# A change to a kernel

A Trainium2 kernel in raw Bass. Each change is traced through the code before it is run; then its result is given, and at the end why.

## The inputs

From the reference program:

~~~python
kernel_name = 'mk_xattn_ffn_d1_seqx_r4_6f6e0c'
~~~

The reference program's inputs, by name, type and shape:

~~~text
x: float32 [8, 512, 512]
ctx_512: float32 [8, 1601, 128]
L0_xattn_Wq: float32 [512, 512]
L0_xattn_Wkv_expand: float32 [1024, 128]
L0_xattn_Wout: float32 [512, 512]
L0_ffn_router_w: float32 [4096, 512]
L0_ffn_router_b: float32 [4096]
L0_ffn_expert_w: float32 [8, 512, 512]
L0_ffn_expert_b: float32 [8, 512]
~~~

## The kernel

This version passes the check below. Parts that the changes do not touch are left out, as marked.

~~~python
from contextlib import ExitStack
import concourse.bass as bass
from concourse import mybir
ALU = mybir.AluOpType
ACT = mybir.ActivationFunctionType
F32 = mybir.dt.float32
F32R = mybir.dt.float32r
BF16 = mybir.dt.bfloat16
AX_X = mybir.AxisListType.X
P = 128
B, S, H = 8, 512, 512
NH, HD = 16, 32
KC = H // P
QB = S // P
HC = P // HD
NE, O = 8, 512
ND = NE - 1
NT = B * S // P
NB = B * KC
# ... lines 20 to 28 left out
def build(nc, x, ctxT, wqT, wkvT, woT, routerT, router_b, expertT, expert_b, out):
    ctx = ExitStack()
    with ctx:
        def sem(name):
            return ctx.enter_context(nc.semaphore(name))
# ... lines 34 to 42 left out
                if at is None:
                    at = self.at
                    self.at += (n + 31) // 32 * 32
                assert at + n <= nc.sbuf_usable_end, (name, at + n)
                return nc.alloc_sbuf_tensor_at(name, shape, dtype, offset=at)
        keep = Place(start)
        ident = keep("ident", [P, P], F32)
        c_all_at = keep.at
        c_all = keep("c_all", [P, NT, NE], F32)
        stats = keep("stats", [P, QB, 6], F32)
        moments = keep("moments", [P, QB, 2], F32)
        rstd = keep("rstd", [P, QB], F32)
        nmean = keep("nmean", [P, QB], F32)
        minus_one = keep("minus_one", [P, 1], F32)
        half = keep("half", [P, 1], F32)
        minus_half = keep("minus_half", [P, 1], F32)
        eps = keep("eps", [P, 1], F32)
        zero = keep("zero", [P, 1], F32)
        turn = keep("turn", [P, 1], F32)
        att = Place(keep.at)
        wq_h = att("wq_h", [P, KC, H], F32R)
        wq_l = att("wq_l", [P, KC, H], F32R)
        wkv_h = att("wkv_h", [P, 2 * H], F32R)
        wkv_l = att("wkv_l", [P, 2 * H], F32R)
        xt = att("xt", [P, QB, H], F32)
        xnT_h = att("xnT_h", [P, KC, S], F32R)
        xnT_l = att("xnT_l", [P, KC, S], F32R)
        ctx_raw = att("ctx_raw", [P, S], F32)
        ctx_h = att("ctx_h", [P, S], F32R)
        ctx_l = att("ctx_l", [P, S], F32R)
        early = (att.at - keep.at) // (4 * KC * O)
        v_sb = att("v_sb", [P, QB, H], F32)
        qk = att("qk", [P, 4, S], F32R)
        QH, QL, KH, KL = range(4)
        qk_st = [att(f"qk_st{i}", [P, 2, HC, S], F32R) for i in range(KC)]
        pT_at = att.at
        pT = [att(f"pT{kb}", [P, HC, S - kb * P], F32) for kb in range(QB)]
# ... lines 80 to 85 left out
        future = att("future", [P, S], F32)
        ident_r = att("ident_r", [P, P], F32R, at=c_all_at)
        mask_r = att("mask_r", [P, P], F32R, at=c_all_at + 4 * P)
        acc = att("acc", [P, HC, S - P], F32)
        o_sb = [att(f"o_sb{i}", [P, S], F32) for i in range(3)]
        prep_at = att.at
        oT_h = att("oT_h", [P, KC, S], F32R)
        oT_l = att("oT_l", [P, KC, S], F32R)
# ... lines 94 to 107 left out
        ffn = Place(keep.at)
        raw_at = ffn.at
        w_l = ffn("w_l", [P, NE, KC, O], F32R)
        w_raw = ffn("w_raw", [P, NE, KC, O], F32, at=raw_at)
        w_h = ffn("w_h", [P, NE, KC, O], F32R)
        w_h_end = ffn.at
        xb = [ffn(f"xb{i}", [P, H], F32) for i in range(2)]
        hT = [ffn(f"hT{i}", [P, 2, KC, P], F32R) for i in range(2)]
# ... lines 116 to 119 left out
        ev_b = ffn("ev_b", [P, 3, O], F32, at=hole_l)
        ev_a = ffn("ev_a", [P, 3, O], F32, at=hole_h)
        rows_e = ffn("rows_e", [P, EARLY, 2, O], F32, at=raw_at + slot * (NE + 2))
        base_e = ffn("base_e", [P, KC, O], F32, at=raw_at + slot * (NE + 2) + 8 * EARLY * O)
        rows_l = ffn("rows_l", [P, ND - EARLY, 2, O], F32, at=raw_at + slot * (NE + 5) - 4 * O)
        base_l = ffn("base_l", [P, KC, O], F32, at=free_at)
        logits_at = ffn.at
        logits = [ffn(f"logits{i}", [P, ND, O], F32) for i in range(2)]
        ev_2 = ffn("ev_2", [P, 3, O], F32, at=logits_at)
        hT += [ffn("hT2", [P, 2, KC, P], F32R, at=logits_at + 12 * O)]
        hT_h = [hT[i][:, 0] for i in range(3)]
        hT_l = [hT[i][:, 1] for i in range(3)]
        ev_first = (ev_a, ev_b, ev_2)
        tree = ffn("tree", [P, 10, O], F32)
        gap = tree[:, 5]
        second = ffn("second", [P, O], F32)
        w2 = ffn("w2", [P, O], F32)
        over = [ffn(f"over{i}", [P, O], F32) for i in range(2)]
        scrap = ffn("scrap", [P, 2, O], BF16)
        ev_c = ffn("ev_c", [P, O], F32)
        ev_d = ffn("ev_d", [P, 2, O], F32)
        junk = ffn("junk", [P, O], BF16)
        nbias = ffn("nbias", [P, 2], F32)
        tanh_sum = ffn("tanh_sum", [P, 2, NE], F32)
        th_sum = ffn("th_sum", [P, 2], F32)
        sign_sum = ffn("sign_sum", [P, 2, NE], F32)
        c_first = ffn("c_first", [P, NE], F32)
        c_taken = ffn("c_taken", [P, 2, NE], F32)
        c_diff = ffn("c_diff", [P, NE], F32)
        c_rest = ffn("c_rest", [P, 1], F32)
        x1 = nc.dram_tensor("x1", [NT * P, H], F32, kind="Internal").ap()
        lg_all = nc.dram_tensor("lg_all", [NT * P, ND * O], F32, kind="Internal").ap()
        w_fix = nc.dram_tensor("w_fix", [NE, H, O], F32, kind="Internal").ap()
        rows_neg = nc.dram_tensor("rows_neg", [NE, KC * O], F32, kind="Internal").ap()
        rows_less = nc.dram_tensor("rows_less", [ND, O], F32, kind="Internal").ap()
        rows_bias = nc.dram_tensor("rows_bias", [ND, O], F32, kind="Internal").ap()
        hT_all = nc.dram_tensor("hT_all", [NT * P, 2 * H], F32, kind="Internal").ap()
        pairs = [ctx.enter_context(nc.psum_tensor(f"pair{i}", [P, 2, 512], F32)) for i in range(2)]
        ps = [ctx.enter_context(nc.psum_tensor(f"ps{i}", [P, 512], F32)) for i in range(4, 8)]
        s_ps = pairs[0]
        e_ps = pairs[1]
        j_ps = ps[2:4]
        o_ps = ps[0]
        d_ps = ps[1]
        r_ps = d_ps[0:HC * QB, 0:P]
        last_o_ps, last_d_ps = j_ps
        l_ps = [pairs[i // 2][:, i % 2, :] for i in range(4)]
        h_ps = ps[0]
        taken_ps = [ps[1][:], ps[2][:]]
        names = """
            const_z const_one const_mask const_r wkv_in wq_in wo_in w_hi w_lo wq_lo wo_lo x_in ctx_in ln_st ln_var ln_rs ln_nm ln_nb xn_ok xT_mm xT_hi xT_lo ctx_split q_mm q_hi q_lo
            k_mm k_hi k_lo stacked0 stacked1 st_ones v_mm v_ok scores negmax turned nm_hi nm_lo rows_in shifted exps causal added pv summed
            logs recips refined o_ok o_hi o_lo wo_mm x1_ok xr_in0 xr_in1 x1_out0 x1_out1
            fw_hi fw_lo prep_in prep_ok prep_out base_in late_in fw_fix fixed fix_erows one_ok xb_in0 xb_in1 ln2_st ln2_var ln2_rs ln2_nm ln2_nb hn_ok
            hT_mm hT_hi hT_lo lg_mm lg_ok lg_first0 lg_first1 lg_first2 lg_out_a lg_out_b lg_out_c lg_in0 lg_in1 top gap_ok th_ok second_ok u_ok w2_ok count first_step c_sum c_half c_ok
            ew_hi ew_lo hT_out0 hT_out1 xe_in0 xe_in1 hT_in0 hT_in1
            y_mm acc y_out
        """.split()
        names += [f"raw{e}_in" for e in range(NE)]
        names += [f"fix{k}_in" for k in range(ND)]
        s = {n: sem(n) for n in names}
        def some(value):
            return not isinstance(value, int) or value > 0
        COUNTS = NE
        SUMS = NE - 1
        FIRSTS = (NE - 1) * 3
# ... lines 186 to 190 left out
        FIRST = 3
        FIRST_ORDER = [(0, 0), (0, 1), (1, 0), (1, 1), (0, 2), (1, 2)]
        FIRST_ORDER += [(k, i) for k in range(2, ND) for i in range(FIRST)]
# ... lines 194 to 207 left out
        def last_sum(i):
            return xr[:, i, :] if i < 2 else o_sb[i - 1][:]
        def f32(ap):
            return ap.bitcast(F32)
# ... lines 212 to 228 left out
        NORMALISED = ((2, 7), (3, 1), (3, 3), (3, 7))
        LAST_GROUP = {3: 0, 5: 1, 7: 2}
        TURNED = {6: (0, 1), 7: (2, 3)}
        OUT_BUF = (0, 1, 2, 0)
        INVERTED = 2
        REFINED = 3
        SCALED = 4
        SPLIT = {(3, 5): 0, (3, 6): 1, (0, 1): -2, (0, 6): -1}
        SPLIT_LAST = {(3, 0): 0, (3, 2): 1, (0, 1): -2, (0, 6): -1}
        ADDS = 2 * (QB - 1)
# ... lines 239 to 252 stand in the diff
        def out_block(c, v, last):
            for i, (c0, v0) in enumerate(OUT_FIRST_LAST if last else OUT_FIRST):
                chunk = (c - c0) * UNITS + v - v0
                if 0 <= chunk < KC:
                    return i, chunk
            return None
        def summed_block(c, v, last):
            step = c * UNITS + v - (0 if last else 1)
            at = out_block(step // UNITS, step % UNITS, last)
            return at[0] if at and at[1] == KC - 1 else None
        SLOTS = {"ln": QB, "ln2": 2}
        NORMED = {"ln": "xn_ok", "ln2": "hn_ok"}
        def over_batches(eng, body, epilogue):
            body(0, True, True, True)
            with eng.Fori(1, B - 2) as b:
                body(b, False, True, True)
            body(B - 2, False, True, False)
            body(B - 1, False, False, False)
# ... lines 271 to 282 left out
        block = ctx.enter_context(nc.Block())
        @block.sync
        def _(sp):
            sp.dma_start(xt[:], x[0:S, :].rearrange("(i p) h -> p i h", p=P)).then_inc(s["x_in"], 16)
# ... lines 287 to 290 left out
            def rows(n, c):
                sp.wait_ge(s["nm_hi"], n + 1)
                sp.wait_ge(s["nm_lo"], n + 1)
                for k, part in enumerate((nm_h, nm_l)):
                    row = slice(STACK + k, STACK + k + 1)
# ... lines 296 to 304 left out
            def tokens(ap, b):
                return ap[b * S:(b + 1) * S, :].rearrange("(i p) h -> p i h", p=P)
# ... lines 307 to 309 left out
            def block(ap, b, i):
                return ap[b * S + i * P:b * S + (i + 1) * P, :]
            def load_residual(b, i):
                before = (b * QB + i) // 2
                if before:
                    sp.wait_ge(s[f"x1_out{i % 2}"], before * 16)
                sp.dma_start(xr[:, i % 2, :], block(x, b, i)).then_inc(s[f"xr_in{i % 2}"], 16)
            def store_sum(b, i):
                sp.wait_ge(s["x1_ok"], b * QB + i + 1)
                sp.dma_start(block(x1, b, i), xr[:, i % 2, :]).then_inc(s[f"x1_out{i % 2}"], 16)
            def body(b, first, more, further):
                for c in range(KC):
# ... lines 322 to 329 left out
                    if not first:
                        if c == 0:
                            load_residual(b - 1, 0)
                            load_residual(b - 1, 1)
                        elif c == 1:
                            store_sum(b - 1, 0)
                            load_residual(b - 1, 2)
                        elif c == 2:
                            store_sum(b - 1, 1)
                            load_residual(b - 1, 3)
# ... lines 340 to 348 left out
                    if first and c == 1:
                        sp.wait_ge(s["prep_ok"], 3)
                        sp.dma_start(rows_less, neg_row[0:ND, :]).then_inc(s["prep_out"], 16)
                        for a in range(KC):
                            cols = slice(a * O, (a + 1) * O)
                            sp.dma_start(rows_neg[:, cols], neg_expert[0:NE, :]).then_inc(s["prep_out"], 16)
                        sp.dma_start(rows_bias, bias_row[0:ND, :]).then_inc(s["prep_out"], 16)
            def load_corrections(c):
                sp.wait_ge(s["shifted"], (NB - KC + c) * UNITS)
                rows, base, ks, done = ((rows_e, base_e, slice(0, EARLY), s["base_in"]) if c == 2 else
                                        (rows_l, base_l, slice(EARLY, ND), s["late_in"]))
                if c == 2:
                    sp.dma_start(base[:], RAW_BASE).then_inc(done, 16)
                sp.dma_start(rows[:, :, 1, :], spread(rows_less[ks, :])).then_inc(done, 16)
                sp.dma_start(rows[0:1, :, 0, :], rows_bias[ks, :].rearrange("k o -> () k o")).then_inc(done, 16)
                if c == 3:
                    sp.wait_ge(s["summed"], NB - 1)
                    sp.dma_start(base[:], RAW_BASE).then_inc(done, 16)
# ... lines 367 to 387 stand in the diff
            sp.dma_start(neg_row[0:ND, :], routerT[0, 0:1, :].broadcast_to([ND, O])).then_inc(s["prep_in"], 16)
            sp.dma_start(bias_row[0:ND, :], router_b[1:NE, :]).then_inc(s["prep_in"], 16)
            sp.dma_start(bias_base[0:ND, :], router_b[0:1, :].broadcast_to([ND, O])).then_inc(s["prep_in"], 16)
            sp.dma_start(neg_expert[0:NE, :], expertT[0, :, :]).then_inc(s["prep_in"], 16)
            stack(1, 1)
            rows(0, 0)
            stack(2, 2)
# ... lines 395 to 402 stand in the diff
                sp.dma_start(hT_all[bass.ds(t * P, P), :], flat(i)).then_inc(s[f"hT_out{i}"], 16)
            def load_turned(t, i):
                sp.dma_start(flat(i), hT_all[bass.ds(t * P, P), :]).then_inc(s[f"hT_in{i}"], 16)
            def load_sum(t, i):
                sp.dma_start(xb[i][:], x1[bass.ds(t * P, P), :]).then_inc(s[f"xe_in{i}"], 16)
            def store_logits(t, part, k, tile, a, b):
                sp.wait_ge(s["lg_ok"], t * ND + k)
                sp.dma_start(logits_of(t, a, b), tile).then_inc(s[f"lg_out_{part}"], 16)
            def load_expert(e):
                sp.dma_start(w_raw[:, e], w_fix[e].rearrange("(c p) o -> p c o", p=P)).then_inc(s[f"raw{e}_in"], 16)
            def router(t, i):
                store_turned(t, i)
                if t + 2 < NT:
                    sp.wait_ge(s["hT_mm"], t + 1)
                    load_block(t + 2, i)
                store_logits(t, "a", 3, ev_a[:], 0, 3)
# ... lines 419 to 430 stand in the diff
                        sp.dma_start(logits_of(i, a, b), ev_first[i][:, 0:b - a, :]).then_inc(s[f"lg_first{i}"], 16)
            first_three()
            for t in range(FIRST, NT - 1):
                router(t, t % 2)
                if t == FIX_EXPERT + EXPERT_FIXES:
                    sp.wait_ge(s["fixed"], EXPERT_FIXES * 16)
                    sp.dma_start(w_fix[:, 0, :], expert_b).then_inc(s["fix_erows"], 16)
            t = NT - 1
            store_turned(t, 1)
            for i in range(2):
                sp.wait_ge(s["hT_mm"], NT - 1 + i)
                load_sum(i, i)
            for i in range(2):
                sp.wait_ge(s[f"hT_out{i}"], NT // 2 * 16)
            sp.wait_ge(s["lg_mm"], t * ND)
            sp.wait_ge(s["fix_erows"], 16)
            sp.wait_ge(s["lg_out_b"], (t - FIRST) * 16)
# ... lines 448 to 473 left out
        @block.tensor
        def _(pe):
            def freed(task, k):
                for name in {"Q": ("q_hi", "q_lo"), "K": ("k_hi", "k_lo"), "V": ("v_ok",),
                             "LNT": ("xT_hi", "xT_lo"), "WO": ("x1_ok",)}[task]:
# ... lines 479 to 484 left out
            def queries(n, c, k):
# ... lines 486 to 488 left out
                cols = slice(c * P, (c + 1) * P)
                mm = three(pe, j_ps[1][:], wq_h[:, k, cols], wq_l[:, k, cols], xnT_h[:, k, :], xnT_l[:, k, :],
# ... lines 491 to 493 left out
            def keys(c, b, bank):
                if c == 0:
                    pe.wait_ge(s["ctx_split"], (b + 1) * 2)
                cols = slice(c * P, (c + 1) * P)
                three(pe, j_ps[bank][:], wkv_h[:, cols], wkv_l[:, cols], ctx_h[:], ctx_l[:], True, True)\
                    .then_inc(s["k_mm"], 1)
            def values(kb):
                rows = slice(kb * P, (kb + 1) * P)
# ... lines 502 to 504 left out
            def project_out(b, i, c, bank):
                rows = slice(i * P, (i + 1) * P)
                mm = three(pe, j_ps[bank][:], oT_h[:, c, rows], oT_l[:, c, rows], wo_h[:, c, :], wo_l[:, c, :],
                           c == 0, c == KC - 1)
                if c == KC - 1:
                    mm.then_inc(s["wo_mm"], 1)
# ... lines 511 to 528 left out
            def turn_maxima(n, c):
                pe.wait_ge(s["negmax"], (n + 1) * UNITS * 2)
                if some(n - 1):
                    pe.wait_ge(s["refined"], 2 * (n - 1))
                pe.transpose(r_ps, nmax[:, c % 2, :], ident[:]).then_inc(s["turned"], 1)
            def shifted_scores(n, c, v, final=False):
# ... lines 535 to 537 left out
                w = S - kb * P
# ... lines 539 to 545 left out
                for j in range(2):
                    hh = 2 * pair + j
                    mm = pe.matmul(dst[:, j, 0:w], qk_st[c][0:STACK + SHIFT_ROWS, 1, hh, kb * P:(kb + 1) * P],
                                   qk_st[c][0:STACK + SHIFT_ROWS, 0, hh, kb * P:S], start=True, stop=not final)
# ... lines 550 to 553 left out
            def values_of(n, c, b, kb):
                pe.wait_ge(s["causal"], n * UNITS + 2 * kb + 2)
                pe.wait_ge(s["v_ok"], b * QB + kb + 1)
                if kb == 0:
                    if some(n):
                        pe.wait_ge(s["o_ok"], n)
                for hh in range(HC):
                    h = c * HC + hh
                    mm = pe.matmul(o_ps[hh * HD:(hh + 1) * HD, kb * P:S], v_sb[:, kb, h * HD:(h + 1) * HD],
# ... lines 563 to 566 left out
            def first_sums(n, turned):
# ... lines 568 to 570 left out
                for hh in range(HC):
                    mm = pe.matmul(d_ps[hh * HD:(hh + 1) * HD, 0:P], ones[:], pT[0][:, hh, 0:P],
                                   start=True, stop=True, tile_position=(0, hh * HD), skip_group_check=True)
                mm.then_inc(s["pv"], 1)
            def other_sums(n):
                pe.wait_ge(s["added"], (n + 1) * ADDS)
                for hh in range(HC):
                    mm = pe.matmul(d_ps[hh * HD:(hh + 1) * HD, P:S], ones[:], acc[:, hh, :],
                                   start=True, stop=True, tile_position=(0, hh * HD), skip_group_check=True)
                mm.then_inc(s["summed"], 1)
            def last_group(kb):
                n, c, b = NB - 1, KC - 1, B - 1
                pe.wait_ge(s["exps"], n * UNITS + 2 * kb + 2)
                if kb == 0:
                    pe.wait_ge(s["x1_ok"], b * QB)
                    freed("Q", n)
                for hh in range(HC):
                    h = c * HC + hh
                    pe.matmul(last_o_ps[hh * HD:(hh + 1) * HD, kb * P:S], v_sb[:, kb, h * HD:(h + 1) * HD],
                              pT[kb][:, hh, :], start=(kb == 0), stop=(kb == QB - 1),
                              tile_position=(0, hh * HD), skip_group_check=True)
                for hh in range(HC):
                    mm = pe.matmul(last_d_ps[hh * HD:(hh + 1) * HD, kb * P:S], ones[:], pT[kb][:, hh, :],
                                   start=(kb == 0), stop=(kb == QB - 1), tile_position=(0, hh * HD),
                                   skip_group_check=True)
                mm.then_inc(s["summed" if kb == QB - 1 else "pv"], 1)
# ... lines 597 to 637 left out
            def body(b, first, more, further):
# ... lines 639 to 643 left out
                for c in range(KC):
                    n = b * KC + c
                    ahead = more or c == 0
                    def project(v):
                        i, chunk = out_block(c, v, last)
                        if i == 0:
                            pe.wait_ge(s["o_hi"], (b - 1) * KC + chunk + 1)
                            pe.wait_ge(s["o_lo"], (b - 1) * KC + chunk + 1)
# ... lines 652 to 695 left out
            def epilogue():
                last_group(QB - 1)
                pe.wait_ge(s["exps"], NB * UNITS)
# ... lines 699 to 705 left out
            def project_last(i, c):
                rows = slice(i * P, (i + 1) * P)
                if i == 0:
                    pe.wait_ge(s["o_hi"], (B - 1) * KC + c + 1)
                    pe.wait_ge(s["o_lo"], (B - 1) * KC + c + 1)
                mm = three(pe, l_ps[(i + 2) % 4], oT_h[:, c, rows], oT_l[:, c, rows], wo_h[:, c, :], wo_l[:, c, :],
                           c == 0, c == KC - 1)
                if c == KC - 1:
                    mm.then_inc(s["wo_mm"], 1)
            def turn_block(t, i):
                pe.wait_ge(s["hn_ok"], t + 1)
                pe.wait_ge(s["one_ok"], t + 1)
                if some(t):
                    pe.wait_ge(s["hT_hi"], t)
                if some(t):
                    pe.wait_ge(s["hT_lo"], t)
                for k in range(KC):
                    mm = pe.transpose(h_ps[:, k * P:(k + 1) * P], xb[i][:, k * P:(k + 1) * P], ident[:])
                mm.then_inc(s["hT_mm"], 1)
            over_batches(pe, body, epilogue)
            def first_three():
                for n, (k, i) in enumerate(FIRST_ORDER):
# ... lines 728 to 730 left out
                    if k == 0:
                        pe.wait_ge(s["hT_hi"], i + 1)
                        pe.wait_ge(s["hT_lo"], i + 1)
                    if n < 4:
                        pe.wait_ge(s["x1_ok"], (B - 1) * QB + n + 1)
# ... lines 736 to 745 left out
            def route(t, i, more):
                pe.wait_ge(s["hT_hi"], t + 1)
                pe.wait_ge(s["hT_lo"], t + 1)
# ... lines 749 to 759 left out
            route(FIRST, 1, True)
# ... lines 761 to 787 left out
        @block.scalar
        def _(act):
            def load_router(k):
                if k == 0:
                    act.wait_ge(s["q_mm"], NB)
                    act.wait_ge(s["k_mm"], NB)
                    act.wait_ge(s["v_mm"], B * QB)
                act.dma_start(w_raw[:, k], raw_router(k)).then_inc(s[f"fix{k}_in"], 16)
            def hi_router(k):
                if k == 0:
                    for pair in range(2):
                        act.wait_ge(s[f"stacked{pair}"], NB * (16 * STACK_DMAS))
# ... lines 800 to 813 left out
                act.activation(qk[:, part], j_ps[bank][:], ACT.Copy, scale=SCALE if name == "q" else 1.0)\
                    .then_inc(s[name + "_hi"], 1)
            def hi_shift(n):
                act.wait_ge(s["turned"], n + 1)
                if some(n * (16 * SHIFT_ROWS)):
                    act.wait_ge(s["rows_in"], n * (16 * SHIFT_ROWS))
                act.activation(nm_h[0:HC * QB, :], r_ps, ACT.Copy).then_inc(s["nm_hi"], 1)
            def hi_outputs(n, c, b):
                act.wait_ge(s["o_ok"], n + 1)
# ... lines 823 to 836 stand in the diff
                act.wait_ge(s["ln_nb"], g + 1 - QB)
                act.activation(xt[:, i, :], xt[:, i, :], ACT.Identity, scale=rstd[:, i:i + 1], bias=nmean[:, i:i + 1])\
                    .then_inc(s["xn_ok"], 1)
            act.preload_act_table_set("natural_log_exp_and_others")
            def stack_second(n):
                act.wait_ge(s["k_hi"], n + 1)
                act.wait_ge(s["k_lo"], n + 1)
                act.wait_ge(s["q_hi"], n + 1)
                act.wait_ge(s["q_lo"], n + 1)
# ... lines 846 to 870 left out
            def body(b, first, more, further):
                last = not more
                for c in range(KC):
                    n = b * KC + c
                    ahead = more or c == 0
                    for v in range(UNITS):
# ... lines 877 to 883 left out
                        act.activation(pT[kb][:, pair:pair + 2, :], src[:, :, 0:S - kb * P], ACT.Exp, bias=zero[:])\
# ... lines 885 to 903 left out
                            if first:
                                act.wait_ge(s["prep_out"], PREPARED)
                            hi_outputs(n - c + d, d % KC, b if d >= 0 else b - 1)
                        if v == INVERTED and not (first and c == 0):
                            inverse(n - 1, (c - 1) % KC)
                        if last and (c, v) in FIXED:
                            load_router(FIXED.index((c, v)))
                        if (c, v) in NORMALISED and further:
                            i = NORMALISED.index((c, v))
# ... lines 913 to 918 stand in the diff
                hi_block(0, 0)
                hi_block(1, 1)
            def hi_block(t, i):
                act.wait_ge(s["hT_mm"], t + 1)
                if t >= FIRST:
                    act.wait_ge(s["lg_mm"], FIRST_ORDER.index((ND - 1, 1)) + 1 if t == FIRST else (t - 1) * ND)
                    act.wait_ge(s[f"hT_out{t % 2}"], t // 2 * 16)
                act.activation(hT_h[i], h_ps[:].rearrange("p (k q) -> p k q", k=KC), ACT.Copy).then_inc(s["hT_hi"], 1)
            over_batches(act, body, epilogue)
# ... lines 928 to 947 left out
            def load_logits(t):
                if t < FIRST:
                    act.wait_ge(s[f"lg_first{t}"], 3 * 16)
                else:
                    for part in "abc":
                        act.wait_ge(s[f"lg_out_{part}"], (t + 1 - FIRST + (t == NT - 1 and part == "c")) * 16)
# ... lines 954 to 960 left out
            def tanh_gap(t):
# ... lines 962 to 969 left out
                act.activation(w2[:], w2[:], ACT.Identity, scale=-0.5, bias=half[:]).then_inc(s["w2_ok"], 1)
            def hi_expert(e):
                act.wait_ge(s[f"raw{e}_in"], 16)
                if e == ND:
                    act.wait_ge(s["lg_out_c"], (NT + 1 - FIRST) * 16)
                act.activation(w_h[:, e], w_raw[:, e], ACT.Copy).then_inc(s["ew_hi"], 1)
            def normed(t, i):
                act.wait_ge(s["ln2_nb"], t - 1)
                act.activation(xb[i][:, 1:H], xb[i][:, 1:H], ACT.Identity, scale=rstd[:, i:i + 1],
                               bias=nbias[:, i:i + 1])\
                    .then_inc(s["hn_ok"], 1)
            def copy_logits(t, k):
                act.wait_ge(s["lg_mm"], t * ND + k + 1)
                if t < NT - 1:
                    if t == FIRST and k in (0, 3):
                        act.wait_ge(s[f"lg_first{k // 3}"], 3 * 16)
                    if t > FIRST and k in (0, 3, 6):
                        act.wait_ge(s[f"lg_out_{'abc'[k // 3]}"], (t - FIRST) * 16)
                    dst = ev_c[:] if k == 6 else (ev_a, ev_b)[k // 3][:, k % 3, :]
                else:
                    if k in (0, 5):
                        act.wait_ge(s["lg_out_a" if k == 0 else "lg_out_c"], (t - FIRST) * 16)
                    if k == 6:
                        act.wait_ge(s["lg_out_a"], (NT - FIRST) * 16)
# ... lines 994 to 1005 left out
            def first_three():
                for n, (k, i) in enumerate(FIRST_ORDER):
# ... lines 1008 to 1016 left out
                    if n == 17:
                        act.wait_ge(s["x1_out0"], B * QB // 2 * 16)
                        act.wait_ge(s["x1_out1"], B * QB // 2 * 16)
# ... lines 1020 to 1072 left out
            for t in range(FIRST, NT):
# ... lines 1074 to 1078 left out
        @block.vector
        def _(dve):
            def statistics(g, slot, src, name):
                dve.bn_stats(stats[:, slot, :], src).then_inc(s[name + "_st"], 1)
            def mean_variance(g, slot, name):
                dve.wait_ge(s[name + "_st"], g + 1)
                if some(g + 1 - SLOTS[name]):
                    dve.wait_ge(s[NORMED[name]], g + 1 - SLOTS[name])
                dve.memset(turn[:], 0.0)
                dve.bn_aggr(moments[:, slot, :], stats[:, slot, :]).then_inc(s[name + "_var"], 1)
            def normed(g, slot, src, dst, name, ok):
                dve.wait_ge(s[name + "_rs"], (g + 1) * 2)
                dve.tensor_scalar(dst, src, moments[:, slot, 0:1], rstd[:, slot:slot + 1], ALU.subtract, ALU.mult)\
# ... lines 1092 to 1095 left out
            def block_statistics(b, i):
# ... lines 1097 to 1099 left out
                mean_variance(b * QB + i, i, "ln")
            def norm_block(i):
                normed(i, i, xt[:, i, :], xt[:, i, :], "ln", "xn_ok")
            def turned_tokens(g, i, bank):
                dve.wait_ge(s["xT_hi"], g + 1)
                cols = slice(i * P, (i + 1) * P)
                dve.tensor_tensor(xnT_l[:, :, cols], j_ps[bank][:].rearrange("p (k q) -> p k q", k=KC),
                                  f32(xnT_h[:, :, cols]), ALU.subtract).then_inc(s["xT_lo"], 1)
            def lo_of(n, part, name, bank):
                dve.wait_ge(s[name + "_hi"], n + 1)
                full, hi = j_ps[bank], f32(qk[:, part - 1])
                if name == "q":
                    dve.scalar_tensor_tensor(qk[:, part], full[:], SCALE, hi, ALU.mult, ALU.subtract)\
# ... lines 1113 to 1115 left out
            def maxima(n, c, v, mask=False):
# ... lines 1117 to 1124 left out
                                      negate=True).then_inc(s["negmax"], 2)
                for j in range(0 if mask else 2):
                    at = (2 * pair + j) * QB + i
                    dve.wait_ge(s["scores"], 2 * u + 1 + j)
                    row = s_ps[:, j, 0:(i + 1) * P]
                    dve.tensor_tensor_reduce(row, row, future[:, S - (i + 1) * P:S], -1.0, -MASKED, ALU.add, ALU.min,
                                             accum_out=nmax[:, c % 2, at:at + 1]).then_inc(s["negmax"], 1)
            def lo_shift(n):
                dve.wait_ge(s["nm_hi"], n + 1)
                if some(n * (16 * SHIFT_ROWS)):
# ... lines 1135 to 1156 stand in the diff
                dve.tensor_tensor(xr[:, i % 2, :], j_ps[bank][:], xr[:, i % 2, :], ALU.add).then_inc(s["x1_ok"], 1)
            def residual_last(i):
                dve.wait_ge(s[f"xr_in{i % 2}"], ((B - 1) * (QB // 2) + i // 2 + 1) * 16)
                dve.wait_ge(s["wo_mm"], (B - 1) * QB + i + 1)
                dve.tensor_tensor(last_sum(i), l_ps[(i + 2) % 4], last_sum(i), ALU.add).then_inc(s["x1_ok"], 1)
            for i in range(QB):
                block_statistics(0, i)
            for i in range(QB):
                norm_block(i)
            turned_tokens(0, 0, 0)
            first_half = slice(0, KC // 2)
            lo_weight(2, wq_l[:, first_half], wq_raw[:, first_half], wq_h[:, first_half], "wq_lo")
            turned_tokens(1, 1, 1)
            turned_tokens(2, 2, 0)
            turned_tokens(3, 3, 1)
            lo_of(0, KL, "k", 0)
# ... lines 1173 to 1186 left out
            def body(b, first, more, further):
                last = not more
                for c in range(KC):
                    n = b * KC + c
                    ahead = more or c == 0
                    for v in range(UNITS):
                        if v == TURN + 1 and (more or c < KC - 1):
                            lo_shift(n + 1)
                        if not (first and c == 0):
                            if v == REFINED:
                                refined(n - 1, (c - 1) % KC)
# ... lines 1198 to 1205 left out
                            for i in TURNED.get(v, ()):
                                turned_tokens((b + 1) * QB + i, i, 1 - i % 2)
                        if (c, v) in STATISTICS and further:
                            block_statistics(b + 2, STATISTICS.index((c, v)))
                        g, vv = target(c, v)
                        if more or c + g < KC:
                            maxima(n + g, (c + g) % KC, vv, masked(c, v))
                        if QUERY.get(v) == KC - 1 and ahead:
                            lo_of(n + AHEAD, QL, "q", 1)
                        if last:
# ... lines 1216 to 1222 stand in the diff
                stats2(1, 1)
                mean_variance(1, 1, "ln2")
                norm2(0, 0)
# ... lines 1226 to 1233 stand in the diff
                w = w_raw[:, k, half]
                if q == 0:
                    dve.wait_ge(s[f"fix{k}_in"], 16)
                    if k == 0:
                        dve.wait_ge(s["base_in"], 3 * 16)
                        dve.wait_ge(s["added"], (NB - 1) * ADDS)
                    if k == EARLY:
                        dve.wait_ge(s["late_in"], 3 * 16)
                rows, base, j = (rows_e, base_e, k) if k < EARLY else (rows_l, base_l, k - EARLY)
                if q < 2:
                    dve.tensor_tensor(w, w, base[:, half], ALU.subtract).then_inc(s["fw_fix"], 1)
                elif q < 4:
                    dve.wait_ge(s["fw_fix"], k * FIXES + q - 1)
                    row = rows[:, j, 1:2, :].broadcast_to([P, KC // 2, O])
                    dve.tensor_tensor(w, w, row, ALU.add).then_inc(s["fw_fix"], 1)
                else:
                    dve.wait_ge(s["fw_fix"], k * FIXES + 3)
                    dve.tensor_copy(w_raw[0:1, k, 0, :], rows[0:1, j, 0, :]).then_inc(s["fw_fix"], 1)
            def fix_rest():
# ... lines 1253 to 1260 stand in the diff
                pieces(2, 2, FIXES)
                for k in range(EARLY, ND):
                    pieces(k, 0, 2)
                    lo_router(k - 1)
                    pieces(k, 2, FIXES)
                    if k == 4:
                        stats2(3, 1)
                        mean_variance(3, 1, "ln2")
                lo_router(ND - 1)
                stats2(4, 0)
                mean_variance(4, 0, "ln2")
                lo_block(3, 1)
            def lo_block(t, i):
                dve.wait_ge(s["hT_hi"], t + 1)
                dve.tensor_tensor(hT_l[i], h_ps[:].rearrange("p (k q) -> p k q", k=KC), f32(hT_h[i]),
                                  ALU.subtract).then_inc(s["hT_lo"], 1)
            def stats2(t, i):
                dve.wait_ge(s[f"xb_in{i}"], (t // 2 + 1) * 16)
                statistics(t, i, xb[i][:], "ln2")
            def norm2(t, i):
                normed(t, i, xb[i][:, 1:H], xb[i][:, 1:H], "ln2", "hn_ok")
# ... lines 1282 to 1284 left out
            for b in range(B):
                body(b, b == 0, b < B - 1, b < B - 2)
            epilogue()
            for k in range(2):
                dve.wait_ge(s[f"x1_out{k}"], B * QB // 2 * 16)
            def best_two(t, piece):
# ... lines 1291 to 1305 left out
                else:
# ... lines 1307 to 1320 left out
                    dve.tensor_scalar(taken_ps[0], gap, 0.0, -1.0, ALU.is_equal, ALU.mult).then_inc(s["count"], 1)
            def finish_c(t, i, step):
                if step == 0:
                    dve.tensor_scalar(c_taken[:, i, NE - 1:NE], th_sum[:, i:i + 1], -0.5, 0.5 * O, ALU.mult, ALU.add)\
                        .then_inc(s["c_half"], 1)
                    dve.wait_ge(s["first_step"], (t + 1) * FIRSTS)
                    dve.tensor_tensor(c_first[:, 1:NE], tanh_sum[:, i, 1:NE], sign_sum[:, i, 1:NE], ALU.add)\
# ... lines 1328 to 1333 left out
                elif step == 2:
                    dve.wait_ge(s["c_half"], t * 4 + 3)
                    dve.scalar_tensor_tensor(c_all[:, t, 1:NE], c_first[:, 1:NE],
                                             0.5, c_diff[:, 1:NE], ALU.mult, ALU.add, accum_out=c_rest[:])\
                        .then_inc(s["c_half"], 1)
                else:
                    dve.wait_ge(s["c_half"], (t + 1) * 4)
                    dve.tensor_scalar(c_all[:, t, 0:1], c_rest[:], -1.0, float(O),
                                      ALU.mult, ALU.add).then_inc(s["c_ok"], 1)
            def weigh(t, e):
                i = t % 2
                at = t * COUNTS
                if e < NE - 1:
# ... lines 1347 to 1352 left out
                    dve.scalar_tensor_tensor(taken_ps[(e + 1) % 2], counted, 0.0, taken_ps[e % 2],
                                             ALU.is_equal, ALU.add).then_inc(s["count"], 1)
                if e == 1:
                    dve.wait_ge(s["w2_ok"], t + 1)
                if e:
                    dve.wait_ge(s["count"], at + e + 1)
                    dve.scalar_tensor_tensor(scrap[:, e % 2, :], taken_ps[e % 2], 1.0, w2[:], ALU.min,
                                             ALU.mult, accum_out=c_taken[:, i, e - 1:e]).then_inc(s["c_sum"], 1)
# ... lines 1361 to 1372 left out
            def route(t, i):
# ... lines 1374 to 1376 left out
                if t + 2 < NT:
                    stats2(t + 2, i)
                    mean_variance(t + 2, i, "ln2")
# ... lines 1380 to 1386 left out
            for t in range(FIRST, NT):
# ... lines 1388 to 1391 left out
            def expert(t, e):
# ... lines 1393 to 1399 left out
                dve.scalar_tensor_tensor(xb[i][:], l_ps[e % 4], c_all[:, t, e:e + 1], xb[i][:], ALU.mult,
                                         ALU.add).then_inc(s["acc"], 1)
# ... lines 1402 to 1411 left out
        @block.gpsimd
        def _(pool):
# ... lines 1414 to 1417 left out
            pool.memset(half[:], 0.5).then_inc(s["const_z"], 1)
            pool.memset(eps[:], EPS).then_inc(s["const_z"], 1)
            pool.memset(zero[:], 0.0).then_inc(s["const_z"], 1)
# ... lines 1421 to 1424 left out
            diagonal = future[:, S - P:S]
# ... lines 1426 to 1429 left out
            pool.tensor_tensor(ident_r[:], ident[:], zero[:].broadcast_to([P, P]), ALU.add).then_inc(s["const_r"], 1)
            pool.tensor_tensor(mask_r[:], diagonal, zero[:].broadcast_to([P, P]), ALU.add).then_inc(s["const_r"], 1)
            def split_context(b):
# ... lines 1433 to 1436 left out
                pool.tensor_tensor(ctx_h[:], ctx_raw[:], zero[:].broadcast_to([P, S]), ALU.add).then_inc(s["ctx_split"], 1)
                pool.wait_ge(s["ctx_split"], b * 2 + 1)
                pool.tensor_tensor(ctx_l[:], ctx_raw[:], f32(ctx_h[:]), ALU.subtract).then_inc(s["ctx_split"], 1)
            def constants():
                rows = slice(STACK, STACK + SHIFT_ROWS)
# ... lines 1442 to 1446 left out
            def lo_outputs(n, c):
                pool.wait_ge(s["o_hi"], n + 1)
                pool.tensor_tensor(oT_l[:, c, :], o_sb[OUT_BUF[c]][:], f32(oT_h[:, c, :]), ALU.subtract)\
                    .then_inc(s["o_lo"], 1)
            def deviation(g, slot, name):
                pool.wait_ge(s[name + "_var"], g + 1)
                if name == "ln2":
# ... lines 1454 to 1457 left out
                pool.tensor_tensor(r, moments[:, slot, 1:2], eps[:], ALU.add).then_inc(s[name + "_rs"], 1)
                pool.wait_ge(s[name + "_rs"], g * 2 + 1)
                pool.tensor_tensor(r, r, minus_half[:], ALU.pow).then_inc(s[name + "_rs"], 1)
            def offset(t, i, name, out):
                pool.wait_ge(s[name + "_rs"], (t + 1) * 2)
                pool.tensor_tensor(out[:, i:i + 1], moments[:, i, 0:1], rstd[:, i:i + 1], ALU.mult)\
                    .then_inc(s[name + "_nm"], 1)
                pool.wait_ge(s[name + "_nm"], t + 1 - SLOTS[name])
                pool.tensor_tensor(out[:, i:i + 1], out[:, i:i + 1], minus_one[:], ALU.mult)\
                    .then_inc(s[name + "_nb"], 1)
            split_context(0)
            def first_deviations():
                pool.wait_ge(s["ln_var"], QB)
                pool.tensor_tensor(rstd[:], moments[:, :, 1], eps[:].broadcast_to([P, QB]), ALU.add).then_inc(s["ln_rs"], 1)
# ... lines 1472 to 1486 left out
            def add(n, v):
                kb, pair = v // 2, 2 * (v % 2)
                at = n * ADDS + v - 2
                heads = slice(pair, pair + 2)
                if kb == 1:
                    if some(n):
                        pool.wait_ge(s["summed"], n)
                    pool.tensor_tensor(acc[:, heads, :], pT[0][:, heads, P:S], pT[1][:, heads, :], ALU.add)\
                        .then_inc(s["added"], 1)
                else:
                    pool.wait_ge(s["added"], at - 1)
                    cols = slice((kb - 1) * P, S - P)
                    pool.tensor_tensor(acc[:, heads, cols], acc[:, heads, cols], pT[kb][:, heads, :], ALU.add)\
# ... lines 1500 to 1509 left out
            router_rows = slice(0, ND)
# ... lines 1511 to 1520 left out
            def add_row(at, k):
                pool.wait_ge(s["prep_out"], PREPARED)
                pool.wait_ge(s["fixed"], at * 16)
                pool.dma_start(whole(w_fix[k]), rows_neg[k:k + 1, :].broadcast_to([P, KC * O]), accum_op=ALU.add,
# ... lines 1525 to 1531 left out
            def body(b, first, more, further):
                for c in range(KC):
                    n = b * KC + c
                    for v in range(UNITS):
                        if n < NB - 1:
                            hide_future(n * UNITS + v, v // 2, v)
                        if v >= 2 and n < NB - 1:
                            pool.wait_ge(s["causal"], n * UNITS + v + 1)
                            add(n, v)
# ... lines 1541 to 1548 left out
            def epilogue():
                lo_outputs(NB - 2, KC - 2)
                lo_outputs(NB - 1, KC - 1)
                deviation(0, 0, "ln2")
            for b in range(B):
                body(b, b == 0, b < B - 1, b < B - 2)
            epilogue()
            deviation(1, 1, "ln2")
            def scales2(t):
                deviation(t, t % 2, "ln2")
                offset(t, t % 2, "ln2", nbias)
# ... lines 1560 to 1580 left out
def kernel(x, ctx_512, L0_xattn_Wq, L0_xattn_Wkv_expand, L0_xattn_Wout, L0_ffn_router_w, L0_ffn_router_b,
# ... lines 1582 to 1585 left out
    arrays = {
        "x": np.asarray(x).reshape(B * S, H),
        "ctxT": np.asarray(ctx_512)[:, :S, :].transpose(0, 2, 1).reshape(B * P, S),
# ... lines 1589 to 1600 left out
    out = nc.dram_tensor(_OUT, (B * S, H), F32, kind="ExternalOutput").ap()
    build(nc, *args, out)
    r = run_bass_kernel_spmd(nc, [arrays], core_ids=[0])
    return np.asarray(r.results[0][_OUT]).reshape(B, S, H)
~~~

## The check

Each version is built for the chip and then run in the instruction-level simulator with its race detector on. The run must end, and the outputs must be finite and agree with the reference within bounds. A version can fail by a data race, a semaphore race, a deadlock, NaN or inf, wrong values, a read of memory that it has not written, or a refusal by the build. The simulator fills memory that was never written with NaN and refuses most reads of bytes that still belong to an earlier tile.

## Change 1, to the kernel above

~~~diff
--- before.py
+++ after.py
@@ -239,14 +239,14 @@
         def key_bank(c):
             return 1 if c in (1, 2) else 0
         def key_step(c):
-            return 6 if c in (1, 2) else 5
+            return 5 if c == 0 else 6
         OUT_FIRST = ((1, 0), (1, 6), (2, 3), (3, 0))
         OUT_FIRST_LAST = ((1, 0), (1, 4), (2, 0), (2, 4))
         def key_rest(c):
-            return {0: (0, 5), 1: (1, 7), 2: (2, 7), 3: (3, 6)}[c]
+            return {0: (0, 5), 1: (1, 7), 2: (2, 7), 3: (3, 7)}[c]
         FIX_EXPERT = 1
         EXPERT_FIXES = 2 * NE
-        FIXED = ((0, 6), (0, 7), (2, 0), (2, 7), (3, 0), (3, 1))
+        FIXED = ((0, 6), (0, 7), (2, 0), (3, 0), (3, 1), (3, 2))
         FIXES = 5
         FIX_EARLY = {(3, 0): tuple((0, q) for q in range(FIXES)) + tuple((1, q) for q in range(3)),
                      (3, 4): tuple((1, q) for q in range(3, FIXES))}
@@ -367,21 +367,28 @@
             def load_block(t, i):
                 sp.dma_start(xb[i][:], x1[bass.ds(t * P, P), :]).then_inc(s[f"xb_in{i}"], 16)
             def epilogue():
-                load_residual(B - 1, 0)
-                load_residual(B - 1, 1)
                 sp.wait_ge(s["shifted"], NB * UNITS)
                 load_block(0, 0)
                 load_block(1, 1)
+                load_residual(B - 1, 0)
+                load_residual(B - 1, 1)
                 for i in range(2, QB):
                     sp.wait_ge(s["o_lo"], NB - QB + i)
                     sp.dma_start(o_sb[i - 1][:], block(x, B - 1, i)).then_inc(s[f"xr_in{i % 2}"], 16)
                 sp.wait_ge(s["pv"], (NB - 1) * QB + 1)
                 sp.dma_start(w_raw[:, ND - 1], raw_router(ND - 1)).then_inc(s[f"fix{ND - 1}_in"], 16)
+                pass_on(0)
                 for i in range(QB):
                     sp.wait_ge(s["x1_ok"], (B - 1) * QB + i + 1)
                     sp.dma_start(block(x1, B - 1, i), last_sum(i)).then_inc(s[f"x1_out{i % 2}"], 16)
-                for k in range(2):
-                    sp.wait_ge(s[f"x1_out{k}"], B * QB // 2 * 16)
+            def flat(i):
+                return f32(hT[i][:]).rearrange("p a k q -> p (a k q)")
+            def pass_on(i):
+                sp.wait_ge(s["hT_mm"], i + 1)
+                load_block(i + 2, i % 2)
+                sp.wait_ge(s["hT_hi"], i + 1)
+                sp.wait_ge(s["hT_lo"], i + 1)
+                sp.dma_start(hT_all[i * P:(i + 1) * P, :], flat(i)).then_inc(s[f"hT_out{i % 2}"], 16)
             load_x(1)
             stack(0, 0)
             sp.dma_start(own_row[0:ND, :], routerT[0, 1:NE, :]).then_inc(s["prep_in"], 16)
@@ -395,8 +402,6 @@
             for b in range(B):
                 body(b, b == 0, b < B - 1, b < B - 2)
             epilogue()
-            def flat(i):
-                return f32(hT[i][:]).rearrange("p a k q -> p (a k q)")
             def store_turned(t, i):
                 sp.wait_ge(s["hT_hi"], t + 1)
                 sp.wait_ge(s["hT_lo"], t + 1)
@@ -419,12 +424,10 @@
                 store_logits(t, "b", 6, ev_b[:], 3, 6)
                 store_logits(t, "c", 7, ev_c[:].rearrange("p (e o) -> p e o", o=O), 6, 7)
             def first_three():
-                for i in range(FIRST):
-                    sp.wait_ge(s["hT_mm"], i + 1)
-                    load_block(i + 2, i % 2)
-                    sp.wait_ge(s["hT_hi"], i + 1)
-                    sp.wait_ge(s["hT_lo"], i + 1)
-                    sp.dma_start(hT_all[i * P:(i + 1) * P, :], flat(i)).then_inc(s[f"hT_out{i % 2}"], 16)
+                for i in range(1, FIRST):
+                    pass_on(i)
+                for k in range(2):
+                    sp.wait_ge(s[f"x1_out{k}"], B * QB // 2 * 16)
                 for a, b in ((0, 3), (3, 6), (6, ND)):
                     for i in range(FIRST):
                         sp.wait_ge(s["lg_ok"], FIRST_ORDER.index((b - 1, i)) + 1)
@@ -823,14 +826,14 @@
                 if c == 0 and some(b * QB):
                     act.wait_ge(s["wo_mm"], b * QB)
                 act.activation(oT_h[:, c, :], o_sb[OUT_BUF[c]][:], ACT.Copy).then_inc(s["o_hi"], 1)
-            def inverse(n, c):
+            def inverse(n, c, totals=d_ps):
                 act.wait_ge(s["summed"], n + 1)
                 before = n - (0, 3, 3, 2)[c]
                 if some(before):
                     act.wait_ge(s["o_lo"], before)
                     act.wait_ge(s["o_hi"], before)
                 o = o_sb[OUT_BUF[c]]
-                act.activation(o[:], d_ps[:], ACT.Ln, bias=zero[:]).then_inc(s["logs"], 1)
+                act.activation(o[:], totals[:], ACT.Ln, bias=zero[:]).then_inc(s["logs"], 1)
                 act.wait_ge(s["logs"], n + 1)
                 act.activation(o[:], o[:], ACT.Exp, bias=zero[:], scale=-1.0).then_inc(s["recips"], 1)
             def norm_tokens(g, i):
@@ -913,6 +916,7 @@
                             norm_tokens((b + 2) * QB + i, i)
             def epilogue():
                 hi_outputs(NB - 2, KC - 2, B - 1)
+                inverse(NB - 1, KC - 1, last_d_ps)
                 hi_router(0)
                 hi_outputs(NB - 1, KC - 1, B - 1)
                 hi_router(1)
@@ -1135,22 +1139,16 @@
                     dve.wait_ge(s["rows_in"], n * (16 * SHIFT_ROWS))
                 rows = slice(0, HC * QB)
                 dve.tensor_tensor(nm_l[rows, :], r_ps, f32(nm_h[rows, :]), ALU.subtract).then_inc(s["nm_lo"], 1)
-            def refined(n, c):
+            def refined(n, c, totals=d_ps):
                 dve.wait_ge(s["recips"], n + 1)
                 o = o_sb[OUT_BUF[c]]
-                dve.scalar_tensor_tensor(d_ps[:], d_ps[:], -1.0, o[:], ALU.mult, ALU.mult).then_inc(s["refined"], 1)
+                dve.scalar_tensor_tensor(totals[:], totals[:], -1.0, o[:], ALU.mult, ALU.mult).then_inc(s["refined"], 1)
                 dve.wait_ge(s["refined"], 2 * n + 1)
-                dve.scalar_tensor_tensor(o[:], d_ps[:], 2.0, o[:], ALU.add, ALU.mult).then_inc(s["refined"], 1)
+                dve.scalar_tensor_tensor(o[:], totals[:], 2.0, o[:], ALU.add, ALU.mult).then_inc(s["refined"], 1)
             def scaled(n, c, totals=o_ps):
                 dve.wait_ge(s["refined"], (n + 1) * 2)
                 o = o_sb[OUT_BUF[c]]
                 dve.tensor_tensor(o[:], totals[:], o[:], ALU.mult).then_inc(s["o_ok"], 1)
-            def divided(n, c):
-                dve.wait_ge(s["summed"], n + 1)
-                dve.wait_ge(s["o_lo"], n - 2)
-                for half in range(2):
-                    cols = slice(half * S // 2, (half + 1) * S // 2)
-                    dve.reciprocal(o_sb[OUT_BUF[c]][:, cols], last_d_ps[:, cols]).then_inc(s["refined"], 1)
             def residual(b, i, bank):
                 dve.wait_ge(s[f"xr_in{i % 2}"], (b * (QB // 2) + i // 2 + 1) * 16)
                 dve.wait_ge(s["wo_mm"], b * QB + i + 1)
@@ -1216,7 +1214,7 @@
                             for k, q in FIX_EARLY.get((c, v), ()):
                                 fix_router(k, q)
             def epilogue():
-                divided(NB - 1, KC - 1)
+                refined(NB - 1, KC - 1, last_d_ps)
                 scaled(NB - 1, KC - 1, last_o_ps)
                 stats2(0, 0)
                 mean_variance(0, 0, "ln2")
@@ -1226,8 +1224,12 @@
                 norm2(1, 1)
                 lo_router(0)
                 lo_block(0, 0)
-                for i in range(QB):
-                    residual_last(i)
+                residual_last(0)
+                residual_last(1)
+                stats2(2, 0)
+                mean_variance(2, 0, "ln2")
+                residual_last(2)
+                residual_last(3)
                 lo_block(1, 1)
             def fix_router(k, q):
                 half = slice(q % 2 * (KC // 2), (q % 2 + 1) * (KC // 2))
@@ -1253,8 +1255,6 @@
                 def pieces(k, a, b):
                     for q in range(a, b):
                         fix_router(k, q)
-                stats2(2, 0)
-                mean_variance(2, 0, "ln2")
                 lo_router(1)
                 pieces(2, 0, 2)
                 lo_block(2, 2)
~~~

### Trace

1. Hunks in order.
- Tables: `key_step(3)` 5→6, `key_rest(3)` (3,6)→(3,7) (`j_ps[0]`, `k_*`). `FIXED` entries 3..5 move later.
- SP epilogue: `load_block(0,0)`/`(1,1)` go before the residual loads (`xb`, `xr`). `pass_on(0)` goes ahead of the last x1 stores, and the two full `x1_out` waits move.
- `flat` moves up, and `first_three` starts at 1 with the `x1_out` waits after the passes.
- ACT: `inverse` takes `totals` and is called with `last_d_ps` (`logs`, `recips`).
- DVE: `refined` takes `totals` and replaces `divided`. `stats2(2,0)` and `mean_variance(2,0)` move between `residual_last(1)` and `(2)`.

2. Tables. `load_router(3..5)` write `w_raw` slots 3, 4, 5 later than before, at (3,0), (3,1), (3,2). `act.wait_ge(s["k_mm"], NB)` stands at k=0, issued at (0,6) of the last batch, and `key_step(0)` stays 5. So it does not wait on work placed behind itself there. For c=3 the key task moves one unit later in bank 0, and `TURNED[7]` also uses both banks. The uses of `key_step` and `key_rest` are left out, so this stays unseen. `freed(...)` names the semaphores for each task.

3. Is the last inverse ordered? `inverse(NB-1, 3, last_d_ps)` waits `summed` >= NB, given by `last_group(QB-1)`. It computes before = NB-3 and waits `o_lo`, `o_hi` >= NB-3. Buffer `OUT_BUF[3]`=0 was last used by n=NB-4, whose split is number NB-3. That reuse is ordered.
- Ln signals `logs`, waited at NB. Exp signals `recips`, waited at NB by `refined`.
- `refined` writes `last_d_ps` in place after Ln has read it, and its second instruction waits 2(NB-1)+1.
- `scaled` waits 2·NB. The removed `divided` also gave two increments, so the total agrees.
- Each VectorE instruction has one PSUM tensor input (`totals`) and one from SBUF (`o`), inside the one-PSUM-input rule of the Trainium skill's PSUM page.
- The value is (2 - d·r)·r, a Newton step. Ln and Exp share the preloaded set.

4. Does ACT block? `hi_outputs(NB-2)` needs `o_ok` NB-1 from `scaled` in the DVE body. Then comes `inverse`, which needs only PE. Then comes `hi_router(0)`, and then `hi_outputs(NB-1)`, which needs DVE's `refined` and `scaled`. The DVE epilogue starts with exactly these. No cycle shows.

5. SP epilogue. `load_block(0,0)` reads x1 block 0. `load_residual(1,0)` has before=2 and waited `x1_out0` >= 32 in an earlier body, so batch 0's stores have landed. `xb` lies at keep+131072..135168, inside `qk_st3` (120832..137216), and `shifted` >= NB*UNITS covers its last reader. `o_sb[1]` and `o_sb[2]` are reloaded after `o_lo` NB-2 and NB-1. These match their users n=NB-3 and NB-2.

6. Can `pass_on(0)` deadlock with the stores behind it? It waits `hT_mm` 1, `hT_hi` 1 and `hT_lo` 1. DVE runs `norm2(0,0)`, `norm2(1,1)`, `lo_router(0)` and `lo_block(0,0)` before any residual. `stats2(2,0)` waits `xb_in0` >= 32, which is `load_block(2,0)`, issued after `hT_mm` 1. DVE reaches its own `x1_out` waits only after all residuals. SP then stores four blocks with `x1_ok` already supplied. Later passes 1 and 2 follow. No cycle is visible.

7. Slot reuse by the moved statistics: `mean_variance(2,0)` waits `ln2_st` 3 and `hn_ok` 1, so block 0's normalisation has read `moments[:,0]`. `xb[0]` is overwritten only after `hT_mm` 1, when PE has read it. Those two reuses hold.

8. What did the old position also order? Formerly `stats2(2,0)` ran in `fix_rest`, and SP issued `load_block(2,0)` only after `x1_out0` and `x1_out1` had reached their full counts. So `ln2_var`=3 implied every last-batch sum was in DRAM. Now `ln2_var`=3 comes after `residual_last(1)`, with blocks 2 and 3 not yet added and no last store necessarily finished. On it hangs Pool: `scales2(2)` is `deviation` then `offset(t, t % 2, "ln2", nbias)`, whose first instruction writes `nbias[:,0]`.

9. Where is `nbias`? Relative to `keep.at`: w_l and w_h take 131072, xb goes to 135168, hT to 143360. With nothing allocated in the hidden lines, the two logits reach 172032 and tree 192512. Then second and w2 reach 196608, over 200704, scrap 202752, ev_c 204800, ev_d 208896 and junk 209920. `nbias` is at 209920..209952.

10. What is there in the attention layout? Up to `ctx_l` is 55296, v_sb ends at 63488, qk at 71680, `qk_st` at 137216 and pT at 157696. The lines 80-85 place small tiles. The code uses `nmax`, `nm_h`, `nm_l` (128 fp32 columns each for the latter two) and `ones`, about 1280 bytes, giving 158976. Then future 161024, acc 167168, o_sb 173312, oT 189696. wo_h and wo_l take 16384, ending at 206080. xr, two rows of 2048, ends near 210176. The placement of wo and xr is left out. If xr is last, `xr[:,1]` covers about 208128..210176 and contains `nbias`. If wo is last, `wo_l`'s tail contains it, and `project_last(2)` and `(3)` may still read it.

11. Does other code support this layout? ACT waits both full `x1_out` counts at n == 17 in `first_three`, before an eviction whose destination is hidden. `ev_d` at 204800..208896 would overlap both xr halves in this layout. That agrees. Blocks 0 and 1 are also normalised without `nbias`, through `norm2`. `offset` starts at block 2.

12. Does any printed wait order Pool's write after the x1 store? `offset` waits `ln2_rs` 6 and `ln2_nm` for its second instruction. `deviation` waits `ln2_var` 3. None involves `x1_out`. SP's store of `last_sum(1)` = `xr[:,1,:]` waits `x1_ok` only, and is issued after `pass_on(0)`. The DMA read and Pool's write run on separate units. Lines 1560-1580 of Pool are left out and could hold a wait, but the diff adds none.

13. The other early consumer: `hT2` is at logits_at+6144, about 149504..153600, inside pT1 and pT2. PE's `last_group` is through with them before `turn_block`. It is safe. `lo_block(2,2)` stays behind DVE's `x1_out` waits, so PE's (0,2) logits keep their order.

14. Weighing. The new inverse path and the SP order close. The moved `mean_variance(2,0)` releases Pool's `nbias` write while the last x1 stores (or `wo_l` reads) are outstanding, and the byte sum places them together, subject to hidden placements. The forecast is a data race between that write and the store of `xr[:,1]`. A hidden Pool wait or another placement would let the version pass.

Verdict before the run: it fails with a data race (chance of passing: 42 in 100).

### Result

The version failed with a semaphore race.

~~~text
SemaphoreRace: DVE (I-11232) waits for semaphore $154 xr_in0 >= 240, which can be met by SP (I-939) (incremented it to 240) and also by SP (I-943) (incremented it to 256): on hardware the wait may pass after either.
~~~

## Trying a fix

`residual_last(0)` waits for `xr_in0` >= 240. The load by I-939, `load_residual(B - 1, 0)`, brings 240; I-943, the `o_sb[1]` load, brings 256. Between them SP waits only for `x1_out1` and `o_lo`, so neither order between their sixteen partial increments nor the wait is fixed. Formerly `load_block(0, 0)` followed the residual loads, and `stats2(0, 0)` had waited for its `xb_in0`; that likely told VectorE that 240 had landed. Moving the residual loads behind the blocks set it off. SP must see 240 before adding more, which keeps the new order; `xr_in1` has the same slip. Separately, steps 8 to 12 find that early `ln2_var` likely lets Pool write `nbias` over `xr[:, 1]` during its store; `offset` needs `x1_out`.

~~~diff
--- before.py
+++ after.py
@@ -375,4 +375,5 @@
                 for i in range(2, QB):
                     sp.wait_ge(s["o_lo"], NB - QB + i)
+                    sp.wait_ge(s[f"xr_in{i % 2}"], ((B - 1) * (QB // 2) + 1) * 16)
                     sp.dma_start(o_sb[i - 1][:], block(x, B - 1, i)).then_inc(s[f"xr_in{i % 2}"], 16)
                 sp.wait_ge(s["pv"], (NB - 1) * QB + 1)
@@ -1557,4 +1558,7 @@
             def scales2(t):
                 deviation(t, t % 2, "ln2")
+                if t == 2:
+                    for k in range(2):
+                        pool.wait_ge(s[f"x1_out{k}"], B * QB // 2 * 16)
                 offset(t, t % 2, "ln2", nbias)
             def less_second(t):
~~~

Both 256 increments now follow the 240 that VectorE counts, so neither wait can be met early. The residual loads need only earlier stores, so SP's new waits close no cycle. Pool's wait stands after `deviation(2)`; the last stores need hT of block 0 and the four sums, which do not depend on `ln2_nb`. The risk is left-out code: another reuse released early by `ln2_var`, or an order lost through the moved full `x1_out` waits. Chance of passing: 66 in 100.

The patched version passed the check.

The run confirms that with SP's 240 waits before the `o_sb` loads no race on `xr_in0` or `xr_in1` is reported; the patched version was not run on a chip. This cures the fault but gives up starting those loads before the residual loads land. Pool's `x1_out` wait rests on left-out placements and was not tested alone, so its need is unproven; it holds `offset` of block 2 until the last stores land.

## Why change 1 failed

The deciding rule is on the Trainium skill's DMA page: when two DMAs in flight share a semaphore, the later one's engine increments can fill the earlier one's count. An increment that a wait does not count is safe if it is ordered after that wait or after the counted increments; it can race only when it is ordered after neither.

Before the change, the likely cover, inferred and not run alone, was `stats2(0, 0)`'s wait for `xb_in0`, whose load stood behind the residual loads. That rests on both loads using the same engines, because by that page completion is not FIFO per issuing engine. On a chip VectorE could add a stale `xr[:, 0, :]`: harm is possible.

The trace in hindsight. Step 5 went wrong. It took up the moved block loads and the reload of `o_sb[1]`, but checked only that the x1 blocks had landed (`x1_out0`, through `load_residual(1, 0)`) and that the buffers were free (`shifted`, `o_lo`). It did not examine the moved `load_residual(B - 1, 0)`, nor list who increments `xr_in0`. Step 14's "the SP order close" therefore rested on no check of `xr_in0`. The diff's reversal of `load_block` and `load_residual` invited that count.

Step 6 also says too much with "`x1_ok` already supplied": `pass_on(0)` ends on `hT_lo` 1, which `lo_block(0, 0)` gives before any residual, so the stores may still have to wait for their sums. Step 4's "needs only PE" overlooks that `inverse` also waits for `o_lo`, which Pool gives. Step 5 also draws "batch 0's stores have landed" from `x1_out0` alone, which counts only blocks 0 and 2 of that batch; block 1, which `load_block(1, 1)` reads, rests on `x1_out1` >= 32, for which `load_residual(1, 1)` waits.

The byte sums of step 9 and the `qk_st3` range of step 5 recount correctly. The `nbias` race of steps 8 to 12 was not reported by the first run, and its overlap depends on placements left out. The patched version adds a Pool wait against it, so its pass does not show whether the race was there.

To carry over. When DMA issues are reordered, list for each semaphore they increment every increment still in flight at each wait threshold, and check that each increment that the wait does not count is ordered after that wait or after the increments that it counts.
